# A change to a kernel

A Trainium2 kernel in raw Bass. Each change is traced through the code before it is run; then its result is given, and at the end why.

## The inputs

The reference program's inputs, by name, type and shape:

~~~text
x: float32 [8, 128, 256]
ctx_1024: float32 [8, 128, 128]
fside_BxSx2_0: float32 [8, 128, 2]
mask_BxS2_bf1: bool [8, 128]
g_xattn: float32 [4]
g_ffn: float32 [4]
L0_xattn_Wq: float32 [256, 2048]
L0_xattn_Wk: float32 [128, 2048]
L0_xattn_Wv: float32 [128, 2048]
L0_xattn_Wo: float32 [2048, 256]
L0_xattn_gq: float32 [128]
L0_xattn_gk: float32 [128]
L0_ffn_gate_W_packed: int32 [2048, 128]
L0_ffn_gate_scales: float32 [2048, 8]
L0_ffn_up_W_packed: int32 [2048, 128]
L0_ffn_up_scales: float32 [2048, 8]
L0_ffn_down_W_packed: int32 [256, 1024]
L0_ffn_down_scales: float32 [256, 64]
L1_xattn_Wq: float32 [256, 256]
L1_xattn_bq: float32 [256]
L1_xattn_Wk: float32 [128, 256]
L1_xattn_bk: float32 [256]
L1_xattn_Wv: float32 [128, 256]
L1_xattn_bv: float32 [256]
L1_xattn_Wkv_dca: float32 [128, 512]
L1_xattn_bkv_dca: float32 [512]
L1_xattn_qn_w: float32 [16]
L1_xattn_qn_b: float32 [16]
L1_xattn_kn_w: float32 [16]
L1_xattn_kn_b: float32 [16]
L1_xattn_kn_dca_w: float32 [16]
L1_xattn_kn_dca_b: float32 [16]
L1_xattn_Wo: float32 [256, 256]
L1_xattn_bo: float32 [256]
L1_ffn_input2: float32 [256, 256]
L1_ffn_scale: float32 []
L1_ffn_scale1: float32 []
L2_xattn_Wq: float32 [256, 2048]
L2_xattn_Wk: float32 [128, 1024]
L2_xattn_Wv: float32 [128, 1024]
L2_xattn_Wo: float32 [2048, 256]
L2_ffn_wq_gate: int32 [704, 256]
L2_ffn_s_gate: float32 [704]
L2_ffn_wq_up: int32 [704, 256]
L2_ffn_s_up: float32 [704]
L2_ffn_wq_down: int32 [256, 704]
L2_ffn_s_down: float32 [256]
L3_xattn_Wq: float32 [256, 256]
L3_xattn_Wkv: float32 [128, 512]
L3_xattn_Wout: float32 [256, 256]
L3_xattn_bout: float32 [256]
L3_ffn_gate_w: float32 [16, 256]
L3_ffn_w1: float32 [16, 256, 176]
L3_ffn_w2: float32 [16, 176, 256]
L3_ffn_sw1: float32 [1, 256, 176]
L3_ffn_sw2: float32 [1, 176, 256]
~~~

## The kernel

This version passes the check below. Parts that the changes do not touch are left out, as marked.

~~~python
from contextlib import ExitStack
# ... lines 2 to 7 stand in the diff
U8 = mybir.dt.uint8
ALU = mybir.AluOpType
ACT = mybir.ActivationFunctionType
AX = mybir.AxisListType.X
P = 128
B = 8
CB = 4
CT = CB * P
D = 256
STAGES = 16
WIDE, FFN, NARROW, FP8 = "wide", "ffn", "narrow", "fp8"
KIND = [WIDE, FFN, NARROW, FP8, WIDE, FFN, NARROW, FFN]
HEADS = 16
MOE_H = 176
EXPERTS = 16
MOE_ALL = (EXPERTS + 1) * MOE_H
# ... lines 24 to 28 left out
TILES = {1: tile_sizes(2048), 5: tile_sizes(HID2), 7: tile_sizes(MOE_ALL)}
FFN_BASE = {n: sum(len(TILES[m // 2]) for m in range(n) if m // 2 in TILES) for n in range(STAGES)}
DOWN_BASE = {n: FFN_BASE[n] - sum(m // 2 in TILES for m in range(n)) for n in range(STAGES)}
TURN_LAG, OUT_LAG = 4, 5
class Narrow:
# ... lines 34 to 44 left out
        self.batch_base = 0 if s == 2 else B
# ... lines 46 to 53 left out
    def spread(self, t, f):
        if self.s == 2:
            return "gpsimd", 2 * t + f + 1
        return ("gpsimd", 2 * B + t + 1) if f else ("vector", t + 1)
    def steps(self):
# ... lines 59 to 66 stand in the diff
            return ctx.enter_context(nc.sbuf_tensor(name, shape, dt))
        sems = {}
        def sem(name):
            sems[name] = ctx.enter_context(nc.semaphore(name))
            return sems[name]
        bank = [ctx.enter_context(nc.psum_tensor(f"bank{i}", [P, 512], F32)) for i in range(8)]
        consts = sb("consts", [P, 552])
        ident = consts[:, 0:128]
# ... lines 75 to 81 left out
        xT = sb("xT", [P, 2, 2, CT])
# ... lines 83 to 101 left out
        neg_max = sb("neg_max", [P, HEADS, CB])
        row_sum = sb("row_sum", [P, HEADS, CB])
        k_ss = sb("k_ss", [P, HEADS, CB])
        any_valid = sb("any_valid", [P, B])
        n_max = sb("n_max", [P, 6, 16])
# ... lines 107 to 118 stand in the diff
            return ap.rearrange(pattern, **kw)
        q_ring, q2_ring, p_ring, pt_ring = ring(S, 0, 2), ring(S, 1024, 2), ring(S, 2048, 4), ring(S, 4096, 2)
        heads = split(H[:, :], "p (h t) -> p h t", h=HEADS)
        L0_wq = split(A[:, 0:4096], "p (f n) -> p f n", f=2)
        L0_wk = A[:, 4096:6144]
# ... lines 124 to 126 left out
        L0_wo = split(Bw[:, 8192:12288], "p (h n) -> p h n", h=HEADS)
        L2_m = split(A[:, 0:4096], "p (f h n) -> p f h n", f=2, h=HEADS)
        L2_wqT = split(Bw[:, 0:4096], "p (h n) -> p h n", h=HEADS)
        L2_wkT = split(Bw[:, 4096:5120], "p (h n) -> p h n", h=8)
        L2_wvT = split(Bw[:, 5120:6144], "p (h n) -> p h n", h=8)
# ... lines 132 to 146 stand in the diff
        nq = {2: split(A[:, 0:512], "p (k n) -> p k n", k=2), 6: split(Bw[:, 4352:4864], "p (k n) -> p k n", k=2)}
        nkv = {2: A[:, 512:1024], 6: Bw[:, 4864:5376]}
        nout = {2: split(A[:, 1536:2048], "p (k n) -> p k n", k=2), 6: split(Bw[:, 5376:5888], "p (k n) -> p k n", k=2)}
        dca_w = A[:, 1024:1536]
        kdca = split(A[:, 2048:4096], "p (f b h k) -> p f b h k", f=2, b=B, h=8)
        vdca = split(A[:, 4096:6144], "p (b n) -> p b n", b=B)
        kT_all = split(A[:, 6144:8192], "p (b f k) -> p b f k", b=B, f=2)
# ... lines 154 to 163 left out
        dca_lnw, dca_lnb = R[:, 1344:1360], R[:, 1360:1376]
        out_bias = {2: R[:, 1376:1632], 6: R[:, 1280:1536]}
        q_tok, q_tmp, dca_diff = S[:, 0:256], S[:, 512:768], S[:, 1024:1280]
        np_ring, npt_ring = ring(S, 2048, 6), ring(R, 3072, 2)
        nqT = ring(X, 0, 2, 256)
# ... lines 169 to 174 stand in the diff
        route_a = split(S[:, 3072:4096], "p (b e j) -> p b e j", b=CB, e=16)
        route_b = split(S[:, 4096:5120], "p (b e j) -> p b e j", b=CB, e=16)
        ld = {k: sem("ld_" + k) for k in (
            "const", "x", "x1", "ctx", "rows", "wq0", "wk0", "wvo0", "fp4_0", "fp4_1", "fp4_2", "L1", "L1rows",
            "L2", "late", "ff2", "moe1")}
        v_chain, tg_ready = sem("v_chain"), sem("tg_ready")
        ones_set, sel_chain, ctxT_mm, ctxT_cp, trig_arg, trig_sin = (
            sem("ones_set"), sem("sel_chain"), sem("ctxT_mm"), sem("ctxT_cp"), sem("trig_arg"), sem("trig_sin"))
        pre_mm, pre_cp = sem("pre_mm"), sem("pre_cp")
        fp4_done, ff2_cast, w8_ready = sem("fp4_done"), sem("ff2_cast"), sem("w8_ready")
        ln_done, xT_mm, xT_cp = sem("ln_done"), sem("xT_mm"), sem("xT_cp")
        y_ready, resid_done, stored = sem("y_ready"), sem("resid_done"), sem("stored")
        k_mm, k_sq, k_cp, k_red, k_rstd, k_scaled_v, k_scaled_g, kT_mm, kT_cp = (
            sem("k_mm"), sem("k_sq"), sem("k_cp"), sem("k_red"), sem("k_rstd"), sem("k_scaled_v"),
            sem("k_scaled_g"), sem("kT_mm"), sem("kT_cp"))
        q_mm, q_cp, q_sq, ss_mm, s_mm, nb, ex, rs, p_norm, pt_mm, pt_cp, ot_mm, ot_cp = (
            sem("q_mm"), sem("q_cp"), sem("q_sq"), sem("ss_mm"), sem("s_mm"), sem("nb"), sem("ex"), sem("rs"),
            sem("p_norm"), sem("pt_mm"), sem("pt_cp"), sem("ot_mm"), sem("ot_cp"))
        mask_set, gqk_set, ss_read = sem("mask_set"), sem("gqk_set"), sem("ss_read")
        g_mm, u_mm, g_act, h_done, d_mm = sem("g_mm"), sem("u_mm"), sem("g_act"), sem("h_done"), sem("d_mm")
        c_kv, c_tok, c_v, c_tr, c_kT = sem("c_kv"), sem("c_tok"), sem("c_v"), sem("c_tr"), sem("c_kT")
        (n_q, n_tok, n_tr, n_qT, n_kbd_v, n_kbd_g, n_vpad, n_s, n_nb, n_ex, n_rs, n_pn, n_ptm, n_ptc_v, n_ptc_a,
         n_otm, n_otc, vpad_zero) = (
            sem("n_q"), sem("n_tok"), sem("n_tr"), sem("n_qT"), sem("n_kbd_v"), sem("n_kbd_g"), sem("n_vpad"),
            sem("n_s"), sem("n_nb"), sem("n_ex"), sem("n_rs"), sem("n_pn"), sem("n_ptm"), sem("n_ptc_v"),
# ... lines 200 to 205 stand in the diff
        def turn_bank(n, f):
            if n == 0 or KIND[(n - 1) // 2] in (WIDE, FP8):
                return f
            if KIND[(n - 1) // 2] == NARROW:
# ... lines 210 to 215 left out
        def _(sp):
            def load(dst, src, what):
                sp.dma_start(dst, src).then_inc(ld[what], 16)
# ... lines 219 to 234 left out
            for p in range(12):
                if p >= 3:
                    sp.wait_ge(fp4_done, 2 * (p - 2))
                name, cols = ("gate", "up", "down")[p // 4], slice(512 * (p % 4), 512 * (p % 4) + 512)
# ... lines 239 to 247 left out
            sp.wait_ge(y_ready, 4)
# ... lines 249 to 253 left out
            sp.wait_ge(y_ready, 8)
# ... lines 255 to 258 left out
            sp.wait_ge(resid_done, 12)
# ... lines 260 to 264 left out
            sp.wait_ge(ln_done, 8)
            load(Bw[:, 0:1408].bitcast(I32), dram["ff2_gate"], "ff2")
            load(Bw[:, 1408:2816].bitcast(I32), dram["ff2_up"], "ff2")
            load(Bw[:, 2816:4352].bitcast(I32), dram["ff2_down"], "ff2")
# ... lines 269 to 278 stand in the diff
                    b = CB * c + 2 * j
                    sp.dma_start(out[b:b + 2].rearrange("b p d -> p b d"), x_sb[:, b:b + 2, :]).then_inc(stored, 16)
            sp.wait_ge(stored, 64)
        @block.tensor
        def _(pe):
            def transpose_x(n, f):
                c = n % 2
                pe.wait_ge(ln_done, n + 1)
                for b in range(CB):
                    src = xn[:, c, b, f::2] if n // 2 == 1 else xn[:, c, b, f * P:(f + 1) * P]
                    mm = nc.tensor.transpose(bank[turn_bank(n, f)][:, b * P:(b + 1) * P], src, ident)
                mm.then_inc(xT_mm, 1)
# ... lines 291 to 316 left out
            def wide(n):
                a, c, s = WIDE_INDEX[n], n % 2, n // 2
                base = HEADS * a
                if s == 0:
                    if a == 0:
                        pe.wait_ge(ld["wk0"], 16)
# ... lines 323 to 326 left out
                        pe.wait_ge(ld["wvo0"], 32)
# ... lines 328 to 331 left out
                        pe.wait_ge(ld["wq0"], 16)
# ... lines 333 to 335 left out
                pe.wait_ge(xT_cp, 2 * n + 2)
# ... lines 337 to 344 left out
                for i in range(HEADS + 4):
# ... lines 346 to 361 left out
                    if 0 <= h < HEADS:
                        qT = q_ring[h % 2]
                        if s == 0:
                            pe.wait_ge(q_sq, base + h + 1)
                            if h == 0:
                                pe.wait_ge(resid_done, 2 * n)
# ... lines 368 to 400 left out
                    if 0 <= h < HEADS:
                        pe.wait_ge(pt_cp, base + h + 1)
                        if h == 0:
                            pe.wait_ge(resid_done, 2 * n)
# ... lines 405 to 414 left out
                for b in range(CB):
                    mm = outputs([b], range(12 if b < 2 else 0, HEADS))
                    if b % 2:
                        mm.then_inc(y_ready, 1)
                    if n == 0:
                        keys0(1, b)
            def context(n, i):
                s, c = n // 2 + 1, n % 2
                na = NAR[s]
                first, every = (2, 3) if s == 2 else (0, 1)
                j = (i - first) // every
                if (i - first) % every or not 0 <= j <= CB:
                    return
                bt = na.batch_base + CB * c + j
                if j:
                    pe.wait_ge(c_tok, bt)
                    if bt >= 2:
                        pe.wait_ge(c_kT, bt - 1)
                    if s == 2:
                        pe.wait_ge(dca_ready, B + 2 if c else 2 * j)
                    for f in range(2):
                        mm = nc.tensor.transpose(bank[5][:, f * P:(f + 1) * P], k_tok[:, f * P:(f + 1) * P], ident)
                    mm.then_inc(c_tr, 1)
                if j < CB:
                    if bt == na.batch_base:
                        pe.wait_ge(ld["L1"] if s == 2 else ld["ff2"], 80 if s == 2 else 128)
                    if bt:
                        pe.wait_ge(c_v, bt)
                    if c and j == 0:
                        pe.wait_ge(xT_cp, 2 * n + 2)
                    nc.tensor.matmul(bank[4][:, :], ctxT[:, CB * c + j, :], nkv[s], start=True, stop=True)\
                        .then_inc(c_kv, 1)
            def dca(n, i):
                if n == 2 and i in DCA_V_STEPS:
                    b = DCA_V_STEPS.index(i)
                    if b == 0:
                        pe.wait_ge(ld["L1"], 80)
                        pe.wait_ge(dca_copied, 2)
                    else:
                        pe.wait_ge(dca_ready, b)
                    if b >= 2:
                        pe.wait_ge(c_kT, b // 2)
                    nc.tensor.matmul(bank[5][:, 0:256], dca_ctx8[:, b, :], dca_w[:, 256:512],
                                     start=True, stop=True).then_inc(dca_mm, 1)
                if n == 3 and i == 0:
                    pe.wait_ge(xT_cp, 8)
                    nc.tensor.matmul(bank[5][:, 0:256], dca_ctx, dca_w[:, 0:256], start=True, stop=True)\
                        .then_inc(dca_mm, 1)
                if n == 3 and i == 4:
                    pe.wait_ge(dca_norm, 1)
                    for f in range(2):
                        mm = nc.tensor.transpose(bank[5][:, f * P:(f + 1) * P], dca_tok[:, f * P:(f + 1) * P], ident)
                    mm.then_inc(dca_tr, 1)
            def project(n, t):
                bt = NAR[n // 2].batch_base + t
                if bt:
                    pe.wait_ge(n_tok, bt)
                if t % CB == 0:
                    pe.wait_ge(xT_cp, 2 * n + 2 + 2 * (t // CB))
                for f in range(2):
                    mm = nc.tensor.matmul(bank[1][:, 0:256], xT[:, t // CB, f, (t % CB) * P:(t % CB + 1) * P],
                                          nq[n // 2][:, f, :], start=(f == 0), stop=(f == 1))
# ... lines 477 to 499 stand in the diff
                            pe.wait_ge(g_act, base + i - 1)
                        for f in range(2):
# ... lines 502 to 538 stand in the diff
                        pe.wait_ge(h_done, base + m + 1)
                        if m == 0:
                            pe.wait_ge(resid_done, 2 * n)
                        for b in range(CB):
                            mm = nc.tensor.matmul(bank[6 + b // 2][:, (b % 2) * D:(b % 2 + 1) * D],
                                                  h_ring[m % 3][0:w, b * P:(b + 1) * P], ff_down[s][0:w, m, :],
                                                  start=(m == 0 and b % 2 == 0), stop=(m == size - 1),
                                                  skip_group_check=True)
                            if m == size - 1 and b % 2:
# ... lines 548 to 553 stand in the diff
                pe.wait_ge(resid_done, 2 * n)
                for j in range(2):
                    for b in (2 * j, 2 * j + 1):
                        for f in range(2):
                            mm = nc.tensor.matmul(bank[6 + j][:, (b % 2) * D:(b % 2 + 1) * D],
                                                  xqT[:, f, b * P:(b + 1) * P], w8[:, f, :],
                                                  start=(f == 0), stop=(f == 1))
                    mm.then_inc(y_ready, 1)
            def narrow(n):
                s = n // 2
                na = NAR[s]
                def turn(t):
                    bt = na.batch_base + t
                    pe.wait_ge(n_tok, bt + 1)
                    if bt:
                        pe.wait_ge(n_qT, bt)
                    if t == CB // 2 + 1:
                        pe.wait_ge(xT_cp, 2 * n + 4)
# ... lines 572 to 574 left out
                def finish(t):
                    pe.wait_ge(n_otc, na.batch_base + t + 1)
                    for f in range(2):
                        if f == 0 and t % 2 == 0:
                            pe.wait_ge(resid_done, 2 * n + max(t // 2 - 1, 0))
# ... lines 580 to 582 left out
                    if t % 2:
                        mm.then_inc(y_ready, 1)
# ... lines 585 to 587 left out
                for i in range(len(steps) + OUT_LAG + 1):
                    if i < len(steps):
                        t, f, g, k, gi = steps[i]
                        bt = na.batch_base + t
                        pe.wait_ge(n_qT, bt + 1)
# ... lines 593 to 606 left out
                    if i in na.turn_steps:
                        m, f = na.turn_steps[i]
                        if (m, f) != (1, 0):
                            pe.wait_ge(xT_cp, 2 * (n + m) + f)
# ... lines 611 to 627 left out
                    if 0 <= j < len(steps):
                        t, f, g, k, gi = steps[j]
                        bt = na.batch_base + t
# ... lines 631 to 633 left out
                        if k == 0:
                            if bt:
                                pe.wait_ge(n_otc, bt)
# ... lines 637 to 642 left out
                        else:
                            pe.wait_ge(n_vpad, 2 * bt + f + 1)
# ... lines 645 to 656 left out
            pe.wait_ge(ld["const"], 16)
            pe.wait_ge(ld["ctx"], 16)
# ... lines 659 to 662 left out
            for n in range(STAGES):
                kind = KIND[n // 2]
                if n == 7:
                    pe.wait_ge(ld["L2"], 64)
                    weight_products(4)
                if kind == NARROW and n % 2:
                    continue
# ... lines 670 to 676 stand in the diff
                act.wait_ge(xT_mm, 2 * n + f + 1)
                dst = xqT[:, f, :] if n // 2 == 3 else xT[:, n % 2, f, :]
                nc.scalar.activation(dst, bank[turn_bank(n, f)][:, :], ACT.Copy).then_inc(xT_cp, 1)
            def copy_products(which):
                base = 0 if which == 0 else 8
                for u in range(8 if which == 0 else 16):
# ... lines 683 to 690 left out
                    nc.scalar.activation(dst, src, ACT.Copy).then_inc(pre_cp, 1)
            def keys0(a, b):
                for g in range(4):
# ... lines 694 to 699 left out
                    nc.scalar.activation(heads[:, 4 * g:4 * g + 4, b * P:(b + 1) * P],
                                         src.rearrange("p (h d) -> p h d", h=4), ACT.Copy).then_inc(k_cp, 1)
            def wide(n):
                a, c, s = WIDE_INDEX[n], n % 2, n // 2
                base = HEADS * a
                if n == 0:
# ... lines 706 to 710 left out
                    act.wait_ge(ld["rows"], 128)
# ... lines 712 to 717 left out
                for i in range(HEADS + 3):
                    if i < HEADS:
# ... lines 720 to 722 left out
                        nc.scalar.activation(q_ring[i % 2], bank[0][:, :], ACT.Copy).then_inc(q_cp, 1)
# ... lines 724 to 729 left out
                    if 0 <= h < HEADS:
# ... lines 731 to 733 left out
                        nc.scalar.activation(pt_ring[h % 2], bank[4][:, :], ACT.Copy).then_inc(pt_cp, 1)
                    h = i - 1
                    if 0 <= h < HEADS:
# ... lines 737 to 739 left out
                        for b in range(CB):
                            cols = slice(b * P, (b + 1) * P)
# ... lines 742 to 747 left out
                for f in range(2):
                    copy_xT(n + 1, f)
                if n == 0:
                    for b in range(CB):
                        keys0(1, b)
# ... lines 753 to 793 stand in the diff
                def copy_qT(t):
                    bt = na.batch_base + t
                    act.wait_ge(n_tr, bt + 1)
                    nc.scalar.activation(nqT[bt % 2], bank[2][:, 0:256], ACT.Copy).then_inc(n_qT, 1)
                steps = list(na.steps())
                copy_qT(0)
                for i in range(len(steps) + OUT_LAG):
# ... lines 801 to 809 left out
                    if i < len(steps):
# ... lines 811 to 817 left out
                        else:
                            for u in range(4):
                                cols = slice(u * na.keys, (u + 1) * na.keys)
# ... lines 821 to 828 left out
                    if 0 <= j < len(steps) and steps[j][3] == na.n - 1:
                        t, f, g, k, gi = steps[j]
                        act.wait_ge(n_otm, gi + 1)
                        nc.scalar.activation(n_out, bank[0][:, 0:256], ACT.Copy).then_inc(n_otc, 1)
# ... lines 833 to 839 left out
            for n in range(STAGES):
                kind = KIND[n // 2]
                if n == 7:
                    copy_products(4)
                if n in (7, 8):
                    for f in range(2):
                        copy_xT(n, f)
# ... lines 847 to 853 stand in the diff
                return ap.unsqueeze(2).broadcast_to(shape)
            def selection():
                rows = sel.rearrange("p (e j) -> p e j", e=EXPERTS + 1)
                nc.gpsimd.memset(sel, 0.0).then_inc(sel_chain, 1)
# ... lines 858 to 862 left out
            def wide(n):
# ... lines 864 to 877 left out
            def narrow(n):
                s = n // 2
                na = NAR[s]
                def pad_v(t, f):
                    bt = na.batch_base + t
                    if t == 0:
                        pool.wait_ge(c_v, na.batch_base + B)
# ... lines 885 to 891 left out
                def spread_k(t, f):
                    if t == 0:
                        pool.wait_ge(c_kT, na.batch_base + B)
# ... lines 895 to 922 left out
            for n in range(STAGES):
                if n in (2, 10):
                    pool.wait_ge(y_ready, 2 * n)
# ... lines 926 to 931 left out
                    nc.gpsimd.memset(H[:, 4096:8192], 0.0).then_inc(vpad_zero, 1)
                if n == 10:
                    pool.wait_ge(resid_done, 12)
                    selection()
                if KIND[n // 2] == WIDE:
# ... lines 937 to 942 stand in the diff
            def link(ins):
                count[0] += 1
                ins.then_inc(v_chain, 1)
                dve.wait_ge(v_chain, count[0])
# ... lines 947 to 950 left out
            def tt(o, a, b, op):
                return nc.vector.tensor_tensor(o, a, b, op)
# ... lines 953 to 1006 left out
            def layer_norm(n):
                moments(n)
                normalise(n)
            def residual(n, j):
# ... lines 1011 to 1017 stand in the diff
                if s == 5:
                    if j:
                        dve.wait_ge(resid_done, 2 * n + 1)
                    t = R[:, 4096:4608].rearrange("p (b d) -> p b d", b=2)
                    link(tt(t, y, down_scale.unsqueeze(1).broadcast_to([P, 2, D]), ALU.mult))
# ... lines 1023 to 1030 left out
                i.then_inc(resid_done, 1)
# ... lines 1032 to 1081 left out
            def wide(n):
# ... lines 1083 to 1089 left out
                elif n == 8:
                    ts(mask_bias, mask8[:, :], 1.0, NEG, ALU.subtract, ALU.mult).then_inc(mask_set, 1)
# ... lines 1092 to 1094 left out
                for i in range(HEADS + 4):
# ... lines 1096 to 1132 left out
                    if i == 4:
                        if n == 0:
                            dve.wait_ge(ld["x1"], 16)
# ... lines 1136 to 1142 left out
            def cast_ff2():
                dve.wait_ge(ld["ff2"], 128)
# ... lines 1145 to 1147 left out
            def route_dve(n):
                k = n - 13
                dve.wait_ge(r_sig, k)
                sg = score[:, :, :].rearrange("p b (g j) -> p (b g) j", j=4)
                m, top2, pair = route[:, 0, :], route[:, 1, 0:16], route[:, 1, 16:32]
                first = True
                for u in range(4):
                    for v in range(u + 1, 4):
# ... lines 1156 to 1160 left out
                        first = False
# ... lines 1162 to 1186 left out
                else:
                    dve.wait_ge(r_tr, 1)
                link(tt(chosen, chosen, total.unsqueeze(2).broadcast_to([P, CB, 16]), ALU.mult))
                part = route[:, 5, 0:32].bitcast(BF16).rearrange("p (b e) -> p b e", b=CB)
                for q in range(3):
# ... lines 1192 to 1195 left out
                        link(tt(chosen, chosen, dst, ALU.subtract))
                    else:
                        nc.vector.tensor_copy(dst, part).then_inc(r_comb, 1)
                dve.wait_ge(r_tr, k)
                nc.vector.tensor_copy(combT, bank[3][:, :]).then_inc(r_combT, 1)
# ... lines 1201 to 1217 stand in the diff
                        o = tt(dst, up, ga, ALU.mult)
                    o.then_inc(h_done, 1)
                    if s == 1:
                        j, part = divmod(i - 2, 3)
# ... lines 1222 to 1226 left out
                            norm_k(c, j, part)
                        if n == 2 and i in DCA_V_STEPS:
                            dca_v(DCA_V_STEPS.index(i))
                        if n == 3 and i == 15:
# ... lines 1231 to 1238 stand in the diff
                link(quantise(flat, w8_tmp[0], w8_tmp[1], scales8[:, 1:2]))
                nc.vector.tensor_copy(w8[:, :, :], w8_raw).then_inc(w8_ready, 1)
            def norm_k(c, j, part):
                t = CB * c + j
                v = k_tok.rearrange("p (h d) -> p h d", d=16)
                if part == 0:
                    dve.wait_ge(c_kv, t + 1)
                    if t == 0:
                        dve.wait_ge(ld["L1rows"], 160)
                    else:
                        dve.wait_ge(c_tr, t)
# ... lines 1250 to 1252 left out
                    tt(v_all[:, t, :].rearrange("p (h d) -> p h d", d=16), kv[:, :, 1, :], bias[:, :, 1, :],
                       ALU.add).then_inc(c_v, 1)
# ... lines 1255 to 1269 left out
            def rope_k(c, j):
                t = CB * c + j
                dve.wait_ge(c_kv, B + t + 1)
                dve.wait_ge(c_tr, B + t)
                i = rope(k_tok, k_tmp, bank[4][:, 0:256], t)
                i.then_inc(c_tok, 1)
                nc.vector.tensor_copy(v_all[:, t, :], bank[4][:, 256:512]).then_inc(c_v, 1)
# ... lines 1277 to 1316 left out
            def tokens(s, t, part):
                bt = NAR[s].batch_base + t
                if part == 0:
                    dve.wait_ge(n_q, bt + 1)
                    if bt:
                        dve.wait_ge(n_tr, bt)
# ... lines 1323 to 1331 left out
                elif s == 2:
                    weigh(v, rstd, ln_w[:, 0:16].unsqueeze(1), ln_b[:, 0:16].unsqueeze(1),
                          [P, 16, 16]).then_inc(n_tok, 1)
                    dve.wait_ge(n_tok, bt + 1)
                elif part == 0:
                    rope(q_tok, q_tmp, bank[1][:, 0:256], t).then_inc(n_tok, 1)
                    dve.wait_ge(n_tok, bt + 1)
            def narrow(n):
                s = n // 2
                na = NAR[s]
                def spread_k(t, f):
                    if t == 0:
                        dve.wait_ge(c_kT, na.batch_base + B)
# ... lines 1345 to 1357 left out
                for i in range(len(steps) + OUT_LAG + 9):
                    if i < len(steps):
# ... lines 1360 to 1365 left out
                        if f == "dca":
                            tt(dca_diff.rearrange("p (h k) -> p h k", h=16), sc,
                               top.unsqueeze(2).broadcast_to([P, 16, 16]), ALU.subtract).then_inc(n_nb, 1)
# ... lines 1369 to 1380 left out
                    for part, later in enumerate((0, 3, 4, 5, 8)):
# ... lines 1382 to 1388 left out
                        elif part == 1:
                            dve.wait_ge(resid_done, 2 * n + 1 + t // 2)
# ... lines 1391 to 1418 left out
            def angles():
                dve.wait_ge(ld["rows"], 128)
# ... lines 1421 to 1449 left out
            dve.wait_ge(ld["x"], 16)
            layer_norm(0)
            for n in range(STAGES):
                kind = KIND[n // 2]
                if n == 2:
                    dve.wait_ge(ld["L1rows"], 160)
                if kind == NARROW:
                    if n % 2 == 0:
                        narrow(n)
# ... lines 1459 to 1464 stand in the diff
                    keys0(1, 0)
                    keys0(1, 1)
                    residual(0, 0)
                    keys0(1, 2)
# ... lines 1469 to 1477 left out
                if n == 6:
                    dve.wait_ge(resid_done, 2 * n + 2)
# ... lines 1480 to 1487 left out
    for off, size in ((280, 16), (536, 4)):
# ... lines 1489 to 1536 left out
    arrays, dram = {}, {}
# ... lines 1538 to 1540 left out
        dram[name] = nc.dram_tensor("in_" + name, a.shape, _mybir.dt.from_np(a.dtype), kind="ExternalInput").ap()
# ... lines 1542 to 1545 left out
~~~

## The check

Each version is built for the chip and then run in the instruction-level simulator with its race detector on. The run must end, and the outputs must be finite and agree with the reference within bounds. A version can fail by a data race, a semaphore race, a deadlock, NaN or inf, wrong values, a read of memory that it has not written, or a refusal by the build. The simulator fills memory that was never written with NaN and refuses most reads of bytes that still belong to an earlier tile.

## Change 1, to the kernel above

~~~diff
--- before.py
+++ after.py
@@ -2,6 +2,7 @@
 import concourse.bass as bass
 from concourse import mybir
 F32 = mybir.dt.float32
+F32R = mybir.dt.float32r
 BF16 = mybir.dt.bfloat16
 I32 = mybir.dt.int32
 U32 = mybir.dt.uint32
@@ -59,8 +60,9 @@
         for t in range(B):
             for k, (f, g) in enumerate(self.order):
                 yield t, f, g, k, self.group_base + t * self.n + k
-GATE_LEAD = {1: 0, 5: 0, 7: 8}
 DOWN_LAG = 2
+MOE_LEAD, MOE_DOWN_LAG = 8, 3
+MOE_TILES = len(TILES[7])
 def build(nc, dram, out):
     with ExitStack() as ctx:
         def sb(name, shape, dt=F32):
@@ -107,12 +109,11 @@
         n_sum = sb("n_sum", [P, 6, 16])
         score = sb("score", [P, CB, 16])
         route = sb("route", [P, 8, CB * 16])
-        A = sb("A", [P, 10240])
-        Bw = sb("Bw", [P, 12288])
-        H = sb("H", [P, 8192])
-        S = sb("S", [P, 5120])
-        R = sb("R", [P, 4608])
-        X = sb("X", [P, 1024])
+        sizes = {"A": 10240, "Bw": 12288, "H": 8192, "S": 5120, "R": 4608, "X": 1024}
+        with ExitStack() as regions:
+            A, Bw, H, S, R, X = (regions.enter_context(nc.sbuf_tensor(name, [P, cols], F32))
+                                 for name, cols in sizes.items())
+        A_r, Bw_r, H_r, S_r, _, X_r = (sb(name + "_r", [P, cols], F32R) for name, cols in sizes.items())
         def ring(region, off, n, cols=512):
             return [region[:, off + i * cols:off + (i + 1) * cols] for i in range(n)]
         def split(ap, pattern, **kw):
@@ -132,15 +133,12 @@
         L2_wo = split(Bw[:, 6144:10240], "p (h n) -> p h n", h=HEADS)
         mask_bias = R[:, 0:1024]
         h_ring = ring(S, 1024, 3)
-        act_ring = {1: ring(S, 0, 2), 5: ring(S, 0, 2), 7: ring(H, 0, 10)}
+        act_ring = ring(S, 0, 2)
         ff0 = [split(Bw[:, 4096 * i:4096 * (i + 1)], "p (k n) -> p k n", k=2) for i in range(3)]
-        ff_gate = {1: ff0[0], 5: split(Bw[:, 0:1408], "p (k n) -> p k n", k=2),
-                   7: split(A[:, 0:2 * MOE_ALL], "p (k n) -> p k n", k=2)}
+        ff_gate = {1: ff0[0], 5: split(Bw[:, 0:1408], "p (k n) -> p k n", k=2)}
         ff_up = {1: ff0[1], 5: split(Bw[:, 1408:2816], "p (k n) -> p k n", k=2)}
         ff_down = {1: split(Bw[:, 8192:12288], "p (m n) -> p m n", n=D),
-                   5: split(Bw[:, 2816:4352], "p (m n) -> p m n", n=D),
-                   7: split(Bw[:, 5888:12032], "p (m n) -> p m n", n=D)}
-        router_w = split(Bw[:, 12032:12064], "p (k n) -> p k n", k=2)
+                   5: split(Bw[:, 2816:4352], "p (m n) -> p m n", n=D)}
         down_scale = R[:, 1024:1280]
         fp4_slot = [(R[:, 1024 * i:1024 * i + 512].bitcast(U32), R[:, 1024 * i + 512:1024 * i + 1024]) for i in range(3)]
         fp4_tmp = ring(R, 3072, 2)
@@ -169,6 +167,16 @@
         n_out = X[:, 512:768]
         kbd = [H[:, 2048 * f:2048 * (f + 1)] for f in range(2)]
         vpad = [H[:, 4096 + 2048 * f:4096 + 2048 * (f + 1)] for f in range(2)]
+        w1_cols, w2_at = 2 * MOE_ALL, 2 * MOE_ALL + 32
+        moe_w1, w1_lo, w1_hi = (split(t[:, 0:w1_cols], "p (k n) -> p k n", k=2) for t in (A, A_r, Bw_r))
+        router_w = split(Bw[:, w1_cols:w2_at], "p (k n) -> p k n", k=2)
+        moe_w2, w2_lo = (split(t[:, w2_at:w2_at + D * MOE_TILES], "p (m n) -> p m n", n=D) for t in (Bw, Bw_r))
+        def w2_high(a, h, m):
+            return a[:, w1_cols + D * m:w1_cols + D * (m + 1)] if m < 16 else h[:, D * (m + 4):D * (m + 5)]
+        moe_act = ring(H, 0, 10)
+        moe_h, h_lo_ring, h_hi_ring = ring(S, 1024, 4), ring(S_r, 1024, 4), ring(S_r, 3072, 4)
+        x_hi, x_lo = (split(t[:, 0:1024], "p (f t) -> p f t", f=2) for t in (S_r, X_r))
+        yT = ring(R, 0, 2)
         sel = R[:, 1536:1536 + MOE_ALL // 2].bitcast(BF16)
         comb_tok = split(R[:, 3072:3584], "p (b e) -> p b e", b=CB)
         combT = R[:, 3584:3840].bitcast(BF16)
@@ -200,6 +208,9 @@
             sem("n_ptc_a"), sem("n_otm"), sem("n_otc"), sem("vpad_zero"))
         dca_copied = sem("dca_copied")
         dca_mm, dca_tr, dca_norm, dca_ready = sem("dca_mm"), sem("dca_tr"), sem("dca_norm"), sem("dca_ready")
+        x_high, x_low, w_high, w_low, h_high, h_low, moe_d, yT_act, yT_dve = (
+            sem("x_high"), sem("x_low"), sem("w_high"), sem("w_low"), sem("h_high"), sem("h_low"), sem("moe_d"),
+            sem("yT_act"), sem("yT_dve"))
         r_mm, r_sig, r_comb, r_tr, r_combT = (
             sem("r_mm"), sem("r_sig"), sem("r_comb"), sem("r_tr"), sem("r_combT"))
         NAR = {s: Narrow(s) for s in (2, 6)}
@@ -269,10 +280,10 @@
             load(Bw[:, 4352:4864], dram["L3_wq"], "ff2")
             load(Bw[:, 4864:5376], dram["L3_wkv"], "ff2")
             load(Bw[:, 5376:5888], dram["L3_wo"], "ff2")
-            load(Bw[:, 5888:12032], dram["moe_w2"], "ff2")
-            load(Bw[:, 12032:12064], dram["router"], "ff2")
+            load(Bw[:, w2_at:w2_at + D * MOE_TILES], dram["moe_w2"], "ff2")
+            load(Bw[:, w1_cols:w2_at], dram["router"], "ff2")
             sp.wait_ge(y_ready, 20)
-            load(A[:, 0:2 * MOE_ALL], dram["moe_w1"], "moe1")
+            load(A[:, 0:w1_cols], dram["moe_w1"], "moe1")
             for c in range(2):
                 for j in range(2):
                     sp.wait_ge(resid_done, 2 * (14 + c) + j + 1)
@@ -477,23 +488,14 @@
                 mm.then_inc(n_q, 1)
             def ffn(n):
                 s, c = n // 2, n % 2
-                base, tiles, lead = FFN_BASE[n], TILES[s], GATE_LEAD[s]
+                base, tiles = FFN_BASE[n], TILES[s]
                 if s == 1:
                     pe.wait_ge(fp4_done, 24)
-                elif s == 5:
+                else:
                     pe.wait_ge(ff2_cast, 3)
-                else:
-                    pe.wait_ge(ld["moe1"], 16)
-                    pe.wait_ge(ld["ff2"], 128)
                 pe.wait_ge(xT_cp, 2 * n + 2)
-                if s == 7:
-                    for b in range(CB):
-                        for f in range(2):
-                            mm = nc.tensor.matmul(bank[2][:, b * 16:(b + 1) * 16], xT[:, c, f, b * P:(b + 1) * P],
-                                                  router_w[:, f, :], start=(f == 0), stop=(f == 1))
-                    mm.then_inc(r_mm, 1)
                 size = len(tiles)
-                for i in range(size + lead + DOWN_LAG):
+                for i in range(size + DOWN_LAG):
                     if i < size:
                         w = tiles[i]
                         if i >= 2:
@@ -502,37 +504,22 @@
                             mm = nc.tensor.matmul(bank[i % 2][0:w, :], ff_gate[s][:, f, i * P:i * P + w],
                                                   xT[:, c, f, :], start=(f == 0), stop=(f == 1))
                         mm.then_inc(g_mm, 1)
-                    m = i - lead
-                    if 0 <= m < size:
-                        w = tiles[m]
-                        if s == 7 and m == 0:
-                            pe.wait_ge(r_comb, n - 13)
-                            for b in range(CB):
-                                mm = nc.tensor.transpose(bank[3][:, b * P:(b + 1) * P], comb_tok[:, b, :], ident)
-                            mm.then_inc(r_tr, 1)
-                            pe.wait_ge(r_combT, n - 13)
-                        if m >= 2:
-                            pe.wait_ge(h_done, base + m - 1)
-                        if s == 7:
-                            mm = nc.tensor.matmul(bank[2 + m % 2][0:w, :], sel[:, m * P:m * P + w], combT[:, :],
-                                                  start=True, stop=True)
-                        else:
-                            for f in range(2):
-                                mm = nc.tensor.matmul(bank[2 + m % 2][0:w, :], ff_up[s][:, f, m * P:m * P + w],
-                                                      xT[:, c, f, :], start=(f == 0), stop=(f == 1))
+                        if i >= 2:
+                            pe.wait_ge(h_done, base + i - 1)
+                        for f in range(2):
+                            mm = nc.tensor.matmul(bank[2 + i % 2][0:w, :], ff_up[s][:, f, i * P:i * P + w],
+                                                  xT[:, c, f, :], start=(f == 0), stop=(f == 1))
                         mm.then_inc(u_mm, 1)
-                    if s in (1, 5):
-                        if s == 1:
-                            dca(n, i)
-                        context(n, i)
-                    if m == size and n + 1 < STAGES:
-                        if s in (1, 5):
-                            pe.wait_ge(c_v, NAR[s + 1].batch_base + CB * c + CB)
-                            pe.wait_ge(c_kT, NAR[s + 1].batch_base + CB * c + CB)
+                    if s == 1:
+                        dca(n, i)
+                    context(n, i)
+                    if i == size:
+                        pe.wait_ge(c_v, NAR[s + 1].batch_base + CB * c + CB)
+                        pe.wait_ge(c_kT, NAR[s + 1].batch_base + CB * c + CB)
                         for f in range(2):
                             transpose_x(n + 1, f)
-                    m -= DOWN_LAG
-                    if m == size - 1 and s in (1, 5) and c:
+                    m = i - DOWN_LAG
+                    if m == size - 1 and c:
                         project(n + 1, 0)
                     if m >= 0:
                         w = tiles[m]
@@ -548,6 +535,73 @@
                                 mm.then_inc(y_ready, 1)
                             elif m < size - 1 and b == CB - 1:
                                 mm.then_inc(d_mm, 1)
+            def moe(n):
+                c, k, base, tiles = n % 2, n - 14, FFN_BASE[n], TILES[7]
+                size = MOE_TILES
+                pe.wait_ge(ld["ff2"], 128)
+                pe.wait_ge(xT_cp, 2 * n + 2)
+                for b in range(CB):
+                    for f in range(2):
+                        mm = nc.tensor.matmul(bank[2][:, b * 16:(b + 1) * 16], xT[:, c, f, b * P:(b + 1) * P],
+                                              router_w[:, f, :], start=(f == 0), stop=(f == 1))
+                mm.then_inc(r_mm, 1)
+                for i in range(size + MOE_LEAD + MOE_DOWN_LAG):
+                    if i < size:
+                        w = tiles[i]
+                        if i == 0:
+                            pe.wait_ge(x_low, k + 1)
+                        pe.wait_ge(w_low, i + 1)
+                        if i >= 2:
+                            pe.wait_ge(g_act, base + i - 1)
+                        for f in range(2):
+                            cols = slice(i * P, i * P + w)
+                            for q, (weights, x) in enumerate(((w1_hi, x_hi), (w1_lo, x_hi), (w1_hi, x_lo))):
+                                mm = nc.tensor.matmul(bank[i % 2][0:w, :], weights[:, f, cols], x[:, f, :],
+                                                      start=(f == 0 and q == 0), stop=(f == 1 and q == 2))
+                        mm.then_inc(g_mm, 1)
+                    m = i - MOE_LEAD
+                    if 0 <= m < size:
+                        w = tiles[m]
+                        if m == 0:
+                            pe.wait_ge(r_comb, k + 1)
+                            for b in range(CB):
+                                mm = nc.tensor.transpose(bank[3][:, b * P:(b + 1) * P], comb_tok[:, b, :], ident)
+                            mm.then_inc(r_tr, 1)
+                            pe.wait_ge(r_combT, k + 1)
+                        if m >= 2:
+                            pe.wait_ge(h_done, base + m - 1)
+                        nc.tensor.matmul(bank[2 + m % 2][0:w, :], sel[:, m * P:m * P + w], combT[:, :],
+                                         start=True, stop=True).then_inc(u_mm, 1)
+                    if m == size and n + 1 < STAGES:
+                        for f in range(2):
+                            transpose_x(n + 1, f)
+                    m -= MOE_DOWN_LAG
+                    if m >= 0:
+                        w = tiles[m]
+                        pe.wait_ge(h_low, size * k + m + 1)
+                        if m == 0:
+                            pe.wait_ge(resid_done, 2 * 14)
+                            if k:
+                                pe.wait_ge(yT_act, k)
+                                pe.wait_ge(yT_dve, k)
+                        for f in range(2):
+                            cols = slice(f * P, (f + 1) * P)
+                            high, low = w2_high(A_r, H_r, m)[0:w, cols], w2_lo[0:w, m, cols]
+                            h_hi, h_lo = h_hi_ring[m % 4][0:w, :], h_lo_ring[m % 4][0:w, :]
+                            for q, (weights, h) in enumerate(((high, h_hi), (low, h_hi), (high, h_lo))):
+                                mm = nc.tensor.matmul(bank[6 + f][:, :], weights, h, start=(m == 0 and q == 0),
+                                                      stop=(m == size - 1 and q == 2))
+                        mm.then_inc(moe_d, 1)
+                pe.wait_ge(yT_act, k + 1)
+                pe.wait_ge(yT_dve, k + 1)
+                pe.wait_ge(xT_cp, 2 * STAGES)
+                pe.wait_ge(resid_done, 2 * n)
+                for b in range(CB):
+                    for f in range(2):
+                        cols = slice((b % 2) * D + f * P, (b % 2) * D + (f + 1) * P)
+                        mm = nc.tensor.transpose(bank[4 + b // 2][:, cols], yT[f][:, b * P:(b + 1) * P], ident)
+                    if b % 2:
+                        mm.then_inc(y_ready, 1)
             def fp8(n):
                 pe.wait_ge(xT_cp, 2 * n + 2)
                 pe.wait_ge(w8_ready, 1)
@@ -670,7 +724,7 @@
                 if n in (7, 8):
                     for f in range(2):
                         transpose_x(n, f)
-                {WIDE: wide, FFN: ffn, NARROW: narrow, FP8: fp8}[kind](n)
+                {WIDE: wide, FFN: moe if n >= 14 else ffn, NARROW: narrow, FP8: fp8}[kind](n)
         @block.scalar
         def _(act):
             def copy_xT(n, f):
@@ -753,41 +807,78 @@
             def ffn(n):
                 s, c = n // 2, n % 2
                 base, tiles = FFN_BASE[n], TILES[s]
-                if s == 7:
-                    act.wait_ge(r_mm, n - 13)
-                    nc.scalar.activation(score[:, :, :], bank[2][:, 0:64].rearrange("p (b e) -> p b e", b=CB),
-                                         ACT.Sigmoid).then_inc(r_sig, 1)
-                elif s == 5:
+                if s == 5:
                     act.wait_ge(ld["late"], 64)
-                ring_ = act_ring[s]
                 for i in range(len(tiles) + 1):
-                    if s in (1, 5):
-                        first, every = (2, 3) if s == 1 else (0, 1)
-                        j = (i - first) // every
-                        if (i - first) % every == 0 and 1 <= j <= CB:
-                            bt = NAR[s + 1].batch_base + CB * c + j
-                            act.wait_ge(c_tr, bt)
-                            nc.scalar.activation(kT_all[:, CB * c + j - 1, :, :],
-                                                 bank[5][:, 0:256].rearrange("p (f k) -> p f k", f=2), ACT.Copy)\
-                                .then_inc(c_kT, 1)
+                    first, every = (2, 3) if s == 1 else (0, 1)
+                    j = (i - first) // every
+                    if (i - first) % every == 0 and 1 <= j <= CB:
+                        bt = NAR[s + 1].batch_base + CB * c + j
+                        act.wait_ge(c_tr, bt)
+                        nc.scalar.activation(kT_all[:, CB * c + j - 1, :, :],
+                                             bank[5][:, 0:256].rearrange("p (f k) -> p f k", f=2), ACT.Copy)\
+                            .then_inc(c_kT, 1)
                     if i == len(tiles):
                         break
                     w = tiles[i]
                     act.wait_ge(g_mm, base + i + 1)
-                    if i >= len(ring_):
-                        act.wait_ge(h_done, base + i - len(ring_) + 1)
-                    dst = ring_[i % len(ring_)][0:w, :]
+                    if i >= 2:
+                        act.wait_ge(h_done, base + i - 1)
+                    dst = act_ring[i % 2][0:w, :]
                     if s == 1:
                         g = nc.scalar.activation(dst, bank[i % 2][0:w, :], ACT.Gelu_apprx_tanh)
-                    elif s == 5:
+                    else:
                         g = nc.scalar.activation(dst, bank[i % 2][0:w, :], ACT.Silu,
                                                  scale=ffn2_scale[0:w, 0, i:i + 1])
-                    else:
-                        g = nc.scalar.activation(dst, bank[i % 2][0:w, :], ACT.Silu)
                     g.then_inc(g_act, 1)
+                for f in range(2):
+                    copy_xT(n + 1, f)
+            def moe(n):
+                c, k, base, tiles = n % 2, n - 14, FFN_BASE[n], TILES[7]
+                size = MOE_TILES
+                def high_weights(i):
+                    w = tiles[i]
+                    nc.scalar.activation(w1_hi[:, :, i * P:i * P + w], moe_w1[:, :, i * P:i * P + w], ACT.Copy)
+                    nc.scalar.activation(w2_high(A_r, H_r, i), moe_w2[:, i, :], ACT.Copy).then_inc(w_high, 1)
+                if k == 0:
+                    act.wait_ge(y_ready, 28)
+                    act.wait_ge(ld["moe1"], 16)
+                    act.wait_ge(ld["ff2"], 128)
+                else:
+                    act.wait_ge(g_mm, base)
+                act.wait_ge(xT_cp, 2 * n + 2)
+                nc.scalar.activation(x_hi, xT[:, c, :, :], ACT.Copy).then_inc(x_high, 1)
+                if k == 0:
+                    high_weights(0)
+                    high_weights(1)
+                act.wait_ge(r_mm, k + 1)
+                nc.scalar.activation(score[:, :, :], bank[2][:, 0:64].rearrange("p (b e) -> p b e", b=CB),
+                                     ACT.Sigmoid).then_inc(r_sig, 1)
+                for i in range(size + MOE_LEAD):
+                    if k == 0 and i + 2 < size:
+                        high_weights(i + 2)
+                    if i < size:
+                        w = tiles[i]
+                        act.wait_ge(g_mm, base + i + 1)
+                        if i >= 10:
+                            act.wait_ge(h_done, base + i - 9)
+                        nc.scalar.activation(moe_act[i % 10][0:w, :], bank[i % 2][0:w, :], ACT.Silu)\
+                            .then_inc(g_act, 1)
+                    m = i - MOE_LEAD
+                    if m >= 0:
+                        w = tiles[m]
+                        act.wait_ge(h_done, base + m + 1)
+                        if size * k + m >= 4:
+                            act.wait_ge(moe_d, size * k + m - 3)
+                        nc.scalar.activation(h_hi_ring[m % 4][0:w, :], moe_h[m % 4][0:w, :], ACT.Copy)\
+                            .then_inc(h_high, 1)
                 if n + 1 < STAGES:
                     for f in range(2):
                         copy_xT(n + 1, f)
+                act.wait_ge(moe_d, size * (k + 1))
+                if k:
+                    act.wait_ge(y_ready, 2 * n)
+                nc.scalar.activation(yT[0], bank[6][:, :], ACT.Copy).then_inc(yT_act, 1)
             def narrow(n):
                 s = n // 2
                 na = NAR[s]
@@ -847,7 +938,7 @@
                 if kind == NARROW and n % 2 == 0:
                     narrow(n)
                 elif kind in (WIDE, FFN):
-                    {WIDE: wide, FFN: ffn}[kind](n)
+                    {WIDE: wide, FFN: moe if n >= 14 else ffn}[kind](n)
         @block.gpsimd
         def _(pool):
             def broadcast(ap, shape):
@@ -937,6 +1028,14 @@
                     wide(n)
                 elif KIND[n // 2] == NARROW and n % 2 == 0:
                     narrow(n)
+                elif n == 14:
+                    for i, w in enumerate(TILES[7]):
+                        pool.wait_ge(w_high, i + 1)
+                        cols = slice(i * P, i * P + w)
+                        nc.gpsimd.tensor_tensor(w1_lo[:, :, cols], moe_w1[:, :, cols], w1_hi[:, :, cols].bitcast(F32),
+                                                ALU.subtract)
+                        nc.gpsimd.tensor_tensor(w2_lo[:, i, :], moe_w2[:, i, :], w2_high(A_r, H_r, i).bitcast(F32), ALU.subtract)\
+                            .then_inc(w_low, 1)
         @block.vector
         def _(dve):
             count = [0]
@@ -1011,7 +1110,7 @@
                 s, c = n // 2, n % 2
                 dve.wait_ge(y_ready, 2 * n + j + 1)
                 x = x_sb[:, CB * c + 2 * j:CB * c + 2 * j + 2, :]
-                y = bank[6 + j][:, :].rearrange("p (b d) -> p b d", b=2)
+                y = bank[(4 if s == 7 else 6) + j][:, :].rearrange("p (b d) -> p b d", b=2)
                 gate = tg[:, s // 2 + 4 * (s % 2):s // 2 + 4 * (s % 2) + 1]
                 if s == 3:
                     gate = scales8[:, 2:3]
@@ -1201,17 +1300,14 @@
             def ffn(n):
                 s, c = n // 2, n % 2
                 base, tiles = FFN_BASE[n], TILES[s]
-                if s == 7:
-                    route_dve(n)
-                elif s == 5:
+                if s == 5:
                     dve.wait_ge(ld["late"], 64)
-                ring_ = act_ring[s]
                 for i, w in enumerate(tiles):
                     dve.wait_ge(g_act, base + i + 1)
                     dve.wait_ge(u_mm, base + i + 1)
                     if i >= 3:
                         dve.wait_ge(d_mm, DOWN_BASE[n] + i - 2)
-                    up, ga, dst = bank[2 + i % 2][0:w, :], ring_[i % len(ring_)][0:w, :], h_ring[i % 3][0:w, :]
+                    up, ga, dst = bank[2 + i % 2][0:w, :], act_ring[i % 2][0:w, :], h_ring[i % 3][0:w, :]
                     if s == 5:
                         o = stt(dst, up, ffn2_scale[0:w, 1, i:i + 1], ga, ALU.mult, ALU.mult)
                     else:
@@ -1231,8 +1327,33 @@
                             quantise_w8()
                     if s == 5 and i < CB:
                         rope_k(c, i)
-                    if i == len(tiles) - 3 and s in (1, 5):
+                    if i == len(tiles) - 3:
                         layer_norm(n + 1)
+            def moe(n):
+                c, k, base, tiles = n % 2, n - 14, FFN_BASE[n], TILES[7]
+                size = MOE_TILES
+                dve.wait_ge(x_high, k + 1)
+                tt(x_lo, xT[:, c, :, :], x_hi.bitcast(F32), ALU.subtract).then_inc(x_low, 1)
+                route_dve(n)
+                for i in range(size + 1):
+                    if i < size:
+                        w = tiles[i]
+                        dve.wait_ge(g_act, base + i + 1)
+                        dve.wait_ge(u_mm, base + i + 1)
+                        if size * k + i >= 4:
+                            dve.wait_ge(moe_d, size * k + i - 3)
+                        tt(moe_h[i % 4][0:w, :], bank[2 + i % 2][0:w, :], moe_act[i % 10][0:w, :], ALU.mult)\
+                            .then_inc(h_done, 1)
+                    m = i - 1
+                    if m >= 0:
+                        w = tiles[m]
+                        dve.wait_ge(h_high, size * k + m + 1)
+                        tt(h_lo_ring[m % 4][0:w, :], moe_h[m % 4][0:w, :], h_hi_ring[m % 4][0:w, :].bitcast(F32),
+                           ALU.subtract).then_inc(h_low, 1)
+                dve.wait_ge(moe_d, size * (k + 1))
+                if k:
+                    dve.wait_ge(y_ready, 2 * n)
+                nc.vector.tensor_copy(yT[1], bank[7][:, :]).then_inc(yT_dve, 1)
             def quantise_w8():
                 flat = w8_raw.rearrange("p k n -> p (k n)")
                 dve.wait_ge(ld["L1"], 80)
@@ -1459,6 +1580,8 @@
                     continue
                 if kind == WIDE:
                     wide(n)
+                elif n >= 14:
+                    moe(n)
                 elif kind == FFN:
                     ffn(n)
                 if n == 0:
~~~

### Trace

1. Diff in order.
 - F32R is added. `GATE_LEAD` goes; `MOE_LEAD, MOE_DOWN_LAG = 8, 3` and `MOE_TILES` come.
 - Regions A, Bw, H, S, R, X are allocated, released, and allocated again as F32R.
 - The stage 14/15 layout changes: router, w2, the high and low parts of w1 and w2, h rings, x_hi/x_lo, yT.
 - Nine semaphores are added; the DMA targets of w2 and router move.
 - `ffn` loses its s == 7 arms on PE, ACT and DVE. `moe` is added on all three, with a weight split on Pool at n == 14.
 - `residual` reads banks 4 and 5 for s == 7.

2. Layout. MOE_ALL = 17·176 = 2992, so w1_cols = 5984 and w2_at = 6016. The old w2 width of 6144 at 256 per tile gives 24 tiles, the last 48 wide. w2 ends at 12160, inside 12288. `w1_hi` takes Bw 0:5984, the router 5984:6016, and `nout[6]` ends at 5888, so the DMA touches no narrow weight. The new tail, 12064:12160, is otherwise named only by stage 0 to 3 weights in the printed code, and the load still follows `ln_done` 8. `w2_high` for m < 16 fills A 5984:10080; for m = 16..23 it fills H 5120:7168, just above `moe_act` at 0:5120.

3. Aliases. The `_r` tensors have the same sizes and order, so a stack allocator gives the same addresses. Would correctness depend on that? Each value is written and read under one name or its `bitcast(F32)`: w1_hi, w1_lo, w2_low, h_hi, h_lo, x_hi and x_lo are written through the F32R names PE reads. Whether the allocator makes any other demand is not in the printed lines. Total space is unchanged.

4. Does ACT overwrite live data in `high_weights(0)`? It first waits `y_ready` 28 (14 stages × 2), `moe1` 16 and `ff2` 128. Eight ff2 loads give 128. PE's last stage 13 output precedes y_ready 28, so kbd, vpad, kT_all, nq and nout are finished. S 0:1024 (x_hi) held q_tok and q_tmp, consumed before then. DVE may still run residual(13) or a layer norm beside the x_hi write; their scratch lines are left out. Stages 2 and 10 already run `layer_norm(n + 1)` while ACT fills S 0:1024, which argues against scratch there.

5. Pool split. `pool.wait_ge(w_high, i + 1)`, then w1_lo = moe_w1 − w1_hi, in place over moe_w1 element by element. ACT read tile i before raising w_high. The increment sits on the second Pool instruction; every core takes its instructions in FIFO order, so its completion covers the first. All operands are in SBUF, legal for GpSimd. PE waits `w_low` i+1 before gate i, and down tile m comes 11 iterations after gate m, so w2_lo and w2_high of m are ready. For the last tile w2 is split on all 128 partitions, all DMA-loaded.

6. x path. ACT waits xT_cp 30, writes x_hi, raises x_high to 1; DVE waits it, writes x_lo over X, raises x_low; PE waits x_low 1. At k = 1 ACT first waits g_mm base = 68 (FFN_BASE[14] = 32 + 12 = 44, plus 24), so all stage 14 gate reads are over.

7. Can the lags deadlock? PE iteration i does gate i (needs silu i−2), up i−8 (needs h_done of tile i−10), down i−11 (needs h_low of i−11).
 - i = 8: up 0; DVE makes tile 0; ACT iteration 8 makes h_hi 0.
 - i = 9: up 1; DVE makes tile 1 and then h_lo 0.
 - i = 11: gate 11 needs silu 9, which follows h_hi 0 only; up 3 needs tile 1; down 0 needs h_low 1, ready. DVE tile 4 needs moe_d 1, now supplied.
 - i = 20: down 9 needs DVE's iteration 10, which needs up 10 (PE iteration 18) and moe_d 7 (down 6, iteration 17). h_hi 9 is ACT iteration 17. No cycle.
 - i = 32: m = 24 transposes stage 15, then down 21; i = 34 does down 23. ACT finishes h_hi 23 at its iteration 31, before copy_xT(15).

8. The stage 15 transpose waits `ln_done` 16, and DVE now ends moe(14) waiting moe_d 24. If layer_norm(15) came after moe(14) on DVE this would hang. Those lines are left out. The narrow DVE loop runs `len(steps) + OUT_LAG + 9` trips, with parts waiting `resid_done, 2 * n + 1 + t // 2`, which looks like the residual-and-norm work of both halves; that is support, not proof.

9. Rings. moe_h and h_lo share bytes. Tile i waits moe_d 24k+i−3, meaning down i−4 is finished with slot i%4. h_hi waits the same count. h_lo reads moe_h written by DVE itself; the `h_high` wait follows h_done through ACT, which closes the same-engine read-after-write. Silu i ≥ 10 waits h_done base+i−9, tile i−10. At k = 1 the first ten slots are free because ACT waited every stage 14 h_done.

10. route_a and route_b overlap h_hi (S 3072:5120). In each stage h_hi follows h_done, issued after `route_dve`. For stage 15, DVE has waited moe_d 24, so PE has read the last h_hi before routing rewrites those bytes.

11. PSUM. Banks 6 and 7 start after resid_done 28; at k = 1 after yT_act 1 and yT_dve 1. Each bank holds one group, `start` only at m = 0, q = 0, so no group clears another. Bank 2 scores are read before r_comb, hence before up 0. Stage 15's router write follows yT_dve 1, after DVE's last read of bank 2. y goes to banks 4 and 5: PE waits xT_cp 32, so any turned x there is evacuated. ACT issues copy_xT(15) before waiting moe_d 24, so no cycle. Stage 15 waits resid_done 30 before overwriting y.

12. yT (R 0:1024) lies below sel at 1536. ACT and DVE wait y_ready 30 before rewriting it at k = 1, so the stage 14 transposes are done. PE waits yT_act and yT_dve k+1 first. Columns (b%2)·256 + f·128 match the residual's two-batch view; y_ready rises at b = 1 and 3, values 29 and 30.

13. Values. hi·hi + lo·hi + hi·lo drops only lo·lo, so accuracy should hold. Both matmul operands are F32R and the producers write F32R outputs. The Trainium skill does not say how GpSimd treats a float32r output; that remains a build risk.

14. Weighing. No printed line shows a certain fault. The riskiest new access is h_hi over the routing scratch and the reused h slots, closed by `dve.wait_ge(moe_d, size * (k + 1))` and the ring waits. Residual risks are the hidden place of layer_norm(15) and builder rules on F32R. The forecast is that the version passes.

Verdict before the run: it passes the check (chance of passing: 77 in 100).

### Result

The version passed the check.

## Why change 1 passed

A near version read memory that it had not written, or went out of bounds:

~~~text
RuntimeError: Attempt to read data for sbuf tensor Bw (id: 39) accessed memory that's potentially conflicting with
  - Bw_r (line 69, 
~~~

From that version to this one:

~~~diff
--- before.py
+++ after.py
@@ -169,5 +169,5 @@
         vpad = [H[:, 4096 + 2048 * f:4096 + 2048 * (f + 1)] for f in range(2)]
         w1_cols, w2_at = 2 * MOE_ALL, 2 * MOE_ALL + 32
-        moe_w1, w1_lo, w1_hi, w1_hi_f32 = (split(t[:, 0:w1_cols], "p (k n) -> p k n", k=2) for t in (A, A_r, Bw_r, Bw))
+        moe_w1, w1_lo, w1_hi = (split(t[:, 0:w1_cols], "p (k n) -> p k n", k=2) for t in (A, A_r, Bw_r))
         router_w = split(Bw[:, w1_cols:w2_at], "p (k n) -> p k n", k=2)
         moe_w2, w2_lo = (split(t[:, w2_at:w2_at + D * MOE_TILES], "p (m n) -> p m n", n=D) for t in (Bw, Bw_r))
@@ -175,6 +175,6 @@
             return a[:, w1_cols + D * m:w1_cols + D * (m + 1)] if m < 16 else h[:, D * (m + 4):D * (m + 5)]
         moe_act = ring(H, 0, 10)
-        moe_h, h_lo_ring, h_hi_ring, h_hi_f32 = ring(S, 1024, 4), ring(S_r, 1024, 4), ring(S_r, 3072, 4), ring(S, 3072, 4)
-        x_hi, x_hi_f32, x_lo = (split(t[:, 0:1024], "p (f t) -> p f t", f=2) for t in (S_r, S, X_r))
+        moe_h, h_lo_ring, h_hi_ring = ring(S, 1024, 4), ring(S_r, 1024, 4), ring(S_r, 3072, 4)
+        x_hi, x_lo = (split(t[:, 0:1024], "p (f t) -> p f t", f=2) for t in (S_r, X_r))
         yT = ring(R, 0, 2)
         sel = R[:, 1536:1536 + MOE_ALL // 2].bitcast(BF16)
@@ -1033,7 +1033,7 @@
                         pool.wait_ge(w_high, i + 1)
                         cols = slice(i * P, i * P + w)
-                        nc.gpsimd.tensor_tensor(w1_lo[:, :, cols], moe_w1[:, :, cols], w1_hi_f32[:, :, cols],
+                        nc.gpsimd.tensor_tensor(w1_lo[:, :, cols], moe_w1[:, :, cols], w1_hi[:, :, cols].bitcast(F32),
                                                 ALU.subtract)
-                        nc.gpsimd.tensor_tensor(w2_lo[:, i, :], moe_w2[:, i, :], w2_high(A, H, i), ALU.subtract)\
+                        nc.gpsimd.tensor_tensor(w2_lo[:, i, :], moe_w2[:, i, :], w2_high(A_r, H_r, i).bitcast(F32), ALU.subtract)\
                             .then_inc(w_low, 1)
         @block.vector
@@ -1334,5 +1334,5 @@
                 size = MOE_TILES
                 dve.wait_ge(x_high, k + 1)
-                tt(x_lo, xT[:, c, :, :], x_hi_f32, ALU.subtract).then_inc(x_low, 1)
+                tt(x_lo, xT[:, c, :, :], x_hi.bitcast(F32), ALU.subtract).then_inc(x_low, 1)
                 route_dve(n)
                 for i in range(size + 1):
@@ -1349,5 +1349,5 @@
                         w = tiles[m]
                         dve.wait_ge(h_high, size * k + m + 1)
-                        tt(h_lo_ring[m % 4][0:w, :], moe_h[m % 4][0:w, :], h_hi_f32[m % 4][0:w, :],
+                        tt(h_lo_ring[m % 4][0:w, :], moe_h[m % 4][0:w, :], h_hi_ring[m % 4][0:w, :].bitcast(F32),
                            ALU.subtract).then_inc(h_low, 1)
                 dve.wait_ge(moe_d, size * (k + 1))
~~~

The change puts two names on what the message treats as the same bytes: `Bw` and `Bw_r`, and likewise for the other regions. The place that breaks most easily is a value written under the F32R name and read back as F32.

ACT writes `w1_hi`, a view of `Bw_r`, and raises `w_high`. In the near version Pool then read it as `w1_hi_f32`, a view of `Bw`. The run stopped on a read of `Bw` that was "potentially conflicting with" `Bw_r`. The message names no instruction, so the pair is likely ACT's write of `w1_hi` and Pool's read. `moe_w2` is still read through `Bw` in the passing version, which points to `w1_hi_f32`.

The passing version reads `w1_hi[:, :, cols].bitcast(F32)`: the tensor that was written, with only the dtype changed. `w2_high(A_r, H_r, i)`, `x_hi` and `h_hi_ring` are treated alike. Whether their earlier forms would also be refused is not run separately.

The rule is inferred from the message, the check's text and the repair: in the simulator most reads must go through the tensor by which the bytes were last written. The near version kept the same waits, such as `pool.wait_ge(w_high, i + 1)`, so its fault is one of naming, not of order. On a chip it would likely read the same bytes; not run.

The trace in hindsight. The forecast was right. Step 3 decided it: "Each value is written and read under one name or its `bitcast(F32)`". Its list leaves out `w2_high`, which the code treats the same way, and step 14 ranked `h_hi` over the routing scratch as the riskiest access instead of this one. Recounted: 24 tiles, w2 ending at 6016 + 6144 = 12160, FFN_BASE 44 then 68, down lag 8 + 3 = 11. Step 4 on scratch and step 8 on the place of `layer_norm(15)` rested on left-out lines; the pass settles both for the simulator. It also settles step 13's doubt whether the build accepts a float32r output on GpSimd, though not how a chip treats one.

To carry over. When a region is allocated twice under two dtypes, check for every read that it uses the tensor through which those bytes were last written, with `bitcast` for the dtype, and not the twin name.
